# A change to a kernel

A Trainium2 kernel in Tile for eight cores. Each change is traced through the code before it is run; then its result is given, and at the end why.

## The reference

~~~python
import numpy as np
import jax
import jax.numpy as jnp
def _softmax(x, axis=-1):
    return jax.nn.softmax(x, axis=axis)
def _gelu(x):
    return jax.nn.gelu(x, approximate=True)
def _silu(x):
    return jax.nn.silu(x)
def _sigmoid(x):
    return jax.nn.sigmoid(x)
def _layernorm(x, axis=-1, eps=1e-05):
    m = jnp.mean(x, axis=axis, keepdims=True)
    v = jnp.var(x, axis=axis, keepdims=True)
    return (x - m) / jnp.sqrt(v + eps)
def _scatter_add(tgt, idx, src, axis=0):
    return tgt.at[idx].add(src)
def _segment_sum(src, seg, n):
    return jax.ops.segment_sum(src, seg, n)
kernel_name = 'mk_seq_postln_d1_jaxref_r8_7db3f8'
def setup_float32(seed: int=0):
    np.random.seed(seed)
    _w = jnp.asarray
    def _L0_attn_setup():
        import jax, jax.numpy as jnp
        import numpy as np
        N_HEADS = 16
        key = jax.random.key(0)
        ks = jax.random.split(key, 8)
        B, T, D = (2, 256, 128)
        hd, rank = (D // N_HEADS, 32)
        std = 0.02
        inp = {'x': jax.random.normal(ks[0], (B, T, D), jnp.float32), 'Wq': jax.random.normal(ks[1], (D, D), jnp.float32) * std, 'bq': jnp.zeros((D,), jnp.float32), 'Wk': jax.random.normal(ks[2], (D, D), jnp.float32) * std, 'bk': jnp.zeros((D,), jnp.float32), 'Wv': jax.random.normal(ks[3], (D, D), jnp.float32) * std, 'bv': jnp.zeros((D,), jnp.float32), 'Wo': jax.random.normal(ks[4], (D, D), jnp.float32) * std, 'bo': jnp.zeros((D,), jnp.float32), 'U': jnp.linalg.qr(jax.random.normal(ks[5], (hd, rank), jnp.float32))[0], 'V': jnp.linalg.qr(jax.random.normal(ks[6], (hd, rank), jnp.float32))[0]}
        return inp
    _L0_attn_in = _L0_attn_setup()
    def _L0_ffn_setup():
        import jax, jax.numpy as jnp
        import numpy as np
        D_MODEL = 128
        NUM_EXPERTS = 8
        HIDDEN = 512
        TOP_K = 2
        key = jax.random.key(0)
        ks = jax.random.split(key, 6)
        x = jax.random.normal(ks[0], (2, 128, D_MODEL), dtype=jnp.float32)
        gate_w = jax.random.normal(ks[1], (NUM_EXPERTS, D_MODEL), dtype=jnp.float32) * (1.0 / np.sqrt(D_MODEL))
        w1 = jax.random.normal(ks[2], (NUM_EXPERTS, HIDDEN, D_MODEL), dtype=jnp.float32) * (1.0 / np.sqrt(D_MODEL))
        b1 = jax.random.normal(ks[3], (NUM_EXPERTS, HIDDEN), dtype=jnp.float32) * 0.01
        w2 = jax.random.normal(ks[4], (NUM_EXPERTS, D_MODEL, HIDDEN), dtype=jnp.float32) * (1.0 / np.sqrt(HIDDEN))
        b2 = jax.random.normal(ks[5], (NUM_EXPERTS, D_MODEL), dtype=jnp.float32) * 0.01
        return {'x': x, 'gate_w': gate_w, 'w1': w1, 'b1': b1, 'w2': w2, 'b2': b2}
    _L0_ffn_in = _L0_ffn_setup()
    _d = {'L0_attn_x': _L0_attn_in['x'], 'L0_attn_Wq': _L0_attn_in['Wq'], 'L0_attn_bq': _L0_attn_in['bq'], 'L0_attn_Wk': _L0_attn_in['Wk'], 'L0_attn_bk': _L0_attn_in['bk'], 'L0_attn_Wv': _L0_attn_in['Wv'], 'L0_attn_bv': _L0_attn_in['bv'], 'L0_attn_Wo': _L0_attn_in['Wo'], 'L0_attn_bo': _L0_attn_in['bo'], 'L0_attn_U': _L0_attn_in['U'], 'L0_attn_V': _L0_attn_in['V'], 'L0_ffn_gate_w': _L0_ffn_in['gate_w'], 'L0_ffn_w1': _L0_ffn_in['w1'], 'L0_ffn_b1': _L0_ffn_in['b1'], 'L0_ffn_w2': _L0_ffn_in['w2'], 'L0_ffn_b2': _L0_ffn_in['b2']}
    _x0 = _d['L0_attn_x']
    _d['L0_attn_x'] = jax.random.normal(jax.random.fold_in(jax.random.key(0), 1), (16, 512, 128), dtype=_x0.dtype)
    del _x0
    return _d
def reference_float32(L0_attn_x, L0_attn_Wq, L0_attn_bq, L0_attn_Wk, L0_attn_bk, L0_attn_Wv, L0_attn_bv, L0_attn_Wo, L0_attn_bo, L0_attn_U, L0_attn_V, L0_ffn_gate_w, L0_ffn_w1, L0_ffn_b1, L0_ffn_w2, L0_ffn_b2):
    def _L0_attn_ref(x, Wq, bq, Wk, bk, Wv, bv, Wo, bo, U, V):
        import jax, jax.numpy as jnp
        import numpy as np
        N_HEADS = 16
        B, T, D = x.shape
        H = N_HEADS
        hd = D // H
        rank = V.shape[1]
        q = (x @ Wq.T + bq).reshape(B, T, H, hd).transpose(0, 2, 1, 3)
        k = (x @ Wk.T + bk).reshape(B, T, H, hd).transpose(0, 2, 1, 3)
        v = (x @ Wv.T + bv).reshape(B, T, H, hd).transpose(0, 2, 1, 3)
        zq = q @ V
        zk = k @ V
        zv = v @ V
        att = jnp.einsum('bhqr,bhkr->bhqk', zq, zk) / jnp.sqrt(jnp.float32(max(rank, 1)))
        att = jax.nn.softmax(att, axis=-1)
        y_r = jnp.einsum('bhqk,bhkr->bhqr', att, zv)
        y = y_r @ U.T
        y = y.transpose(0, 2, 1, 3).reshape(B, T, D)
        return y @ Wo.T + bo
    def _L0_ffn_ref(x, gate_w, w1, b1, w2, b2):
        import jax, jax.numpy as jnp
        import numpy as np
        D_MODEL = 128
        NUM_EXPERTS = 8
        HIDDEN = 512
        TOP_K = 2
        B, S, D = x.shape
        xf = x.reshape(-1, D)
        T = xf.shape[0]
        gate_logits = xf @ gate_w.T
        gate_probs = jax.nn.softmax(gate_logits, axis=-1)
        topk_scores, topk_idx = jax.lax.top_k(gate_probs, TOP_K)
        topk_scores = topk_scores / jnp.sum(topk_scores, axis=-1, keepdims=True)
        combine = jnp.zeros((T, NUM_EXPERTS), dtype=x.dtype)
        combine = combine.at[jnp.arange(T)[:, None], topk_idx].set(topk_scores)
        h = jax.nn.relu(jnp.einsum('td,ehd->teh', xf, w1) + b1)
        expert_out = jnp.einsum('teh,edh->ted', h, w2) + b2
        out = jnp.einsum('ted,te->td', expert_out, combine)
        return out.reshape(B, S, D)
    x = L0_attn_x
    x = _layernorm(x + _L0_attn_ref(x, L0_attn_Wq, L0_attn_bq, L0_attn_Wk, L0_attn_bk, L0_attn_Wv, L0_attn_bv, L0_attn_Wo, L0_attn_bo, L0_attn_U, L0_attn_V), axis=-1)
    x = _layernorm(x + _L0_ffn_ref(x, L0_ffn_gate_w, L0_ffn_w1, L0_ffn_b1, L0_ffn_w2, L0_ffn_b2), axis=-1)
    return x
_drawn_inputs = setup_float32
def setup_float32(seed=0):
    import zlib
    import numpy as np
    out = dict(_drawn_inputs(seed))
    spreads = {'L0_attn_bq': (0.0, 0.8),
     'L0_attn_bk': (0.0, 0.8),
     'L0_attn_bv': (0.0, 0.1),
     'L0_attn_bo': (0.0, 0.1)}
    factors = {'L0_attn_Wq': 8.0,
     'L0_attn_Wk': 8.0,
     'L0_attn_Wv': 3.771,
     'L0_ffn_b1': 8.0,
     'L0_ffn_b2': 8.0}
    for name, (base, spread) in spreads.items():
        noise = np.random.default_rng([zlib.crc32(name.encode()), seed]).standard_normal(out[name].shape)
        drawn = base * np.exp(spread * noise) if base else spread * noise
        out[name] = jnp.asarray(drawn.astype(out[name].dtype))
    for name, factor in factors.items():
        out[name] = (out[name] * factor).astype(out[name].dtype)
    return out
def setup_inputs():
    return {k: jnp.asarray(v).astype(jnp.bfloat16) for k, v in setup_float32(0).items()}
def reference(**inputs):
    out = reference_float32(**{k: v.astype(jnp.float32) for k, v in inputs.items()})
    return jax.tree.map(lambda v: v.astype(jnp.bfloat16), out)
~~~

## The kernel

This version passes the check below.

~~~python
import contextlib
import math
import numpy as np
from concourse import bass, mybir
F32 = mybir.dt.float32
BF16 = mybir.dt.bfloat16
U32 = mybir.dt.uint32
ACT = mybir.ActivationFunctionType
OP = mybir.AluOpType
AX = mybir.AxisListType
ET = mybir.EngineType
H = 16
T = 512
D = 128
NB = 2
E = 8
HID = 512
EPS = 1e-5
BETA = 0.125
CHUNKS = [(0, 0, 256), (0, 256, 256), (1, 0, 256), (1, 256, 256)]
PSUM_BUFS = {"s": 7, "o": 1}
CLS = {'b': 5, 'h': 3, 'm': 2}
BURST = 3
COMB = (0, -1)
RACT = 0
RSTD_POOL = False
WARM_COLS = 6600
TICK = 3.413
LAT = 0.2
LOOK = 0.25
R_LO = 1e-35
R_HI = 1e30
SAFE = 70.0
def input_shard_spec():
    return {"L0_attn_x": (("core_a", "core_b", "hbm"), None, None)}
class Buf:
    def __init__(self, tag, cap, make, cls=None):
        self.tag, self.cap, self.make, self.cls = tag, cap, make, cls
        self.users = []
        self.tile = None
        self.up = False
    def __getitem__(self, i):
        return self.tile[i]
class Op:
    def __init__(self, idx, engs, fn, prio, after):
        self.idx, self.engs, self.fn, self.prio, self.after = idx, engs, fn, prio, after
        self.deps = set()
        self.bufs = []
        self.cols = 0
        self.done = None
class Planner:
    def __init__(self):
        self.ops = []
        self.w = {}
        self.r = {}
    def add(self, engs, fn, reads=(), writes=(), prio=50.0, after=0.0):
        op = Op(len(self.ops), engs, fn, prio, after)
        for k in list(reads) + list(writes):
            if isinstance(k, Buf):
                op.bufs.append(k)
                k.users.append(op)
        for k in reads:
            if k in self.w:
                op.deps.update(self.w[k])
            self.r.setdefault(k, []).append(op)
        for k in writes:
            if k in self.r and self.r[k]:
                op.deps.update(o for o in self.r[k] if o is not op)
                self.w[k] = [op]
                self.r[k] = []
            else:
                op.deps.update(self.w.get(k, []))
                self.w.setdefault(k, [])
                self.w[k] = self.w[k] + [op]
        op.deps.discard(op)
        self.ops.append(op)
        return op
    def plan(self, filler):
        free = {}
        t_eng = {"PE": 0.0, "DVE": 0.0, "ACT": 0.0, "POOL": 0.0, "SP": 0.0}
        pend = {o.idx: o for o in self.ops}
        slots = {}
        order = []
        live = []
        hist = []
        t = 0.0
        def release(now):
            for b in list(live):
                if all(u.done is not None and u.done + LAT * 0.5 <= now for u in b.users):
                    live.remove(b)
                    slots[b.tag] = slots.get(b.tag, 0) - 1
                    if b.cls:
                        slots[b.cls] = slots.get(b.cls, 0) - 1
        while pend:
            release(t)
            progress = True
            while progress:
                progress = False
                for eng in t_eng:
                    if t_eng[eng] > t + 1e-9:
                        continue
                    best = None
                    soon = False
                    if eng == "ACT" and LOOK > 0:
                        for o in pend.values():
                            if o.prio < 2 and eng in o.engs and all(d.done is not None and d.done + LAT < t + LOOK for d in o.deps):
                                soon = True
                                break
                    for o in pend.values():
                        if eng not in o.engs or o.after > t:
                            continue
                        if soon and len(o.engs) > 1 and o.prio > 5:
                            continue
                        ok = True
                        for d in o.deps:
                            if d.done is None:
                                ok = False
                                break
                            lat = 0.06 if d.eng == eng and eng != "PE" else (0.0 if d.eng == eng else LAT)
                            if d.done + lat > t + 1e-9:
                                ok = False
                                break
                        if not ok:
                            continue
                        need = {}
                        caps = {}
                        for b in o.bufs:
                            if not b.up:
                                need[b.tag] = need.get(b.tag, 0) + 1
                                caps[b.tag] = b.cap
                                if b.cls:
                                    need[b.cls] = need.get(b.cls, 0) + 1
                                    caps[b.cls] = CLS[b.cls]
                        if any(slots.get(k, 0) + n > caps[k] for k, n in need.items()):
                            continue
                        key = (o.prio + o.engs[eng][1], o.idx)
                        if best is None or key < best[0]:
                            best = (key, o)
                    if best is None and eng == "PE" and pend:
                        recent = sum(p.cols for p in hist if p.done > t - TICK)
                        if recent < WARM_COLS:
                            o = filler()
                            if slots.get(o.bufs[0].tag, 0) < o.bufs[0].cap - 1 and slots.get("h", 0) < CLS["h"]:
                                o.idx = -1
                                best = (None, o)
                    if best is not None:
                        o = best[1]
                        if eng == "PE":
                            hist.append(o)
                        for b in o.bufs:
                            if not b.up:
                                b.up = True
                                slots[b.tag] = slots.get(b.tag, 0) + 1
                                if b.cls:
                                    slots[b.cls] = slots.get(b.cls, 0) + 1
                                live.append(b)
                        o.eng = eng
                        o.done = t + o.engs[eng][0]
                        t_eng[eng] = o.done
                        pend.pop(o.idx, None)
                        order.append(o)
                        progress = True
            cand = [v for v in t_eng.values() if v > t + 1e-9]
            for o in self.ops + hist:
                if o.done is not None:
                    for v in (o.done, o.done + 0.06, o.done + LAT * 0.5, o.done + LAT):
                        if v > t + 1e-9 and v < t + 3:
                            cand.append(v)
                elif o.after > t:
                    cand.append(o.after)
            assert cand, "planner stuck: %d left" % len(pend)
            t = min(cand) + 1e-6
        self.total = max(o.done for o in self.ops)
        return order
def kernel(tc, ins, outs):
    nc = tc.nc
    V, S, G, PE = nc.vector, nc.scalar, nc.gpsimd, nc.tensor
    x = ins["L0_attn_x"]
    out = outs[0]
    bfnp = mybir.dt.np(BF16) if hasattr(mybir.dt, "np") else __import__("ml_dtypes").bfloat16
    eye = np.eye(128, dtype=np.float32)
    hm = (np.arange(128)[:, None] // 8 == np.arange(16)[None, :]).astype(np.float32)
    amat = eye - 1.0 / 128.0
    bmat = np.full((128, 128), BETA, np.float32)
    cb_d = nc.inline_tensor(np.concatenate([eye, amat, bmat, hm], axis=1).astype(bfnp), name="cstb")
    io = np.tile(np.arange(8, dtype=np.float32)[None, :], (128, 2))
    epsc = np.full((128, 1), EPS, np.float32)
    r32 = np.arange(128)[:, None] % 32
    ko = ((r32 == 8) | (r32 == 9)).astype(np.float32)
    k8 = (r32 == 8).astype(np.float32) * SAFE
    cst_d = nc.inline_tensor(np.concatenate([io, epsc, ko, k8], axis=1), name="cst")
    spr = np.zeros((128, 4, 128), np.float32)
    for h in range(16):
        spr[h, h // 4, 32 * (h % 4) + 8] = -1.0
    spr_d = nc.inline_tensor(spr.reshape(128, 512).astype(bfnp), name="spr")
    sel = np.zeros((128, 17, 128), np.float32)
    sel[0, 16, :] = 1.0
    for e in range(8):
        sel[e, e, :] = 1.0 / (128.0 * BETA)
        sel[e, 8 + e, :] = 1.0
    sel_d = nc.inline_tensor(sel.reshape(128, 17 * 128).astype(bfnp), name="sel")
    NC = len(CHUNKS)
    with contextlib.ExitStack() as es:
        const = es.enter_context(tc.tile_pool(name="const", bufs=1))
        work = es.enter_context(tc.tile_pool(name="work", bufs=2))
        ps = es.enter_context(tc.psum_pool(name="ps", bufs=2))
        S.preload_act_table_set("natural_log_exp_and_others")
        xT = [const.tile([128, 1, T], BF16, name=f"xT{b}") for b in range(NB)]
        wq = const.tile([128, D], BF16, name="wq")
        wk = const.tile([128, D], BF16, name="wk")
        wv = const.tile([128, D], BF16, name="wv")
        wo = const.tile([128, D], BF16, name="wo")
        vt = const.tile([8, 8], BF16, name="vt")
        ut = const.tile([8, 8], BF16, name="ut")
        cs = const.tile([128, 19], F32, name="cs")
        cb = const.tile([128, 400], BF16, name="cb")
        selb = const.tile([128, 17, 128], BF16, name="selb")
        sprb = const.tile([128, 4, 128], BF16, name="sprb")
        bq = const.tile([128, 1], BF16, name="bq")
        bv = const.tile([128, 1], BF16, name="bv")
        bo = const.tile([128, D], BF16, name="bo")
        G.memset(bo[:], 0.0)
        gw = const.tile([E, D], BF16, name="gw")
        b1 = const.tile([128, HID], BF16, name="b1")
        G.memset(b1[:], 0.0)
        b2 = const.tile([128, D], BF16, name="b2")
        G.memset(b2[:], 0.0)
        xr = [const.tile([128, nq // 128, D], BF16, name=f"xr{i}") for i, (_, _, nq) in enumerate(CHUNKS)]
        w1T = [const.tile([128, 1, HID], BF16, name=f"w1T{e}") for e in range(E)]
        w2T = [const.tile([128, 4, D], BF16, name=f"w2T{e}") for e in range(E)]
        nc.sync.dma_start(out=cb[:], in_=cb_d[:, :])
        nc.scalar.dma_start(out=wk[:], in_=ins["L0_attn_Wk"][:, :])
        nc.scalar.dma_start(out=wq[:], in_=ins["L0_attn_Wq"][:, :])
        with nc.allow_non_contiguous_dma(reason="tiny"):
            nc.gpsimd.dma_start(out=vt[:], in_=ins["L0_attn_V"][:, :].rearrange("i r -> r i"))
        for b in range(NB):
            nc.sync.dma_start_transpose(out=xT[b][:], in_=x[b, :, :])
        nc.gpsimd.dma_start(out=cs[:], in_=cst_d[:, :])
        nc.gpsimd.dma_start(out=bq[:], in_=ins["L0_attn_bq"][:].unsqueeze(1))
        nc.gpsimd.dma_start(out=sprb[:], in_=spr_d[:, :].rearrange("k (g m) -> k g m", g=4))
        with nc.allow_non_contiguous_dma(reason="tiny"):
            nc.gpsimd.dma_start(out=ut[:], in_=ins["L0_attn_U"][:, :].rearrange("i r -> r i"))
        nc.sync.dma_start(out=wv[:], in_=ins["L0_attn_Wv"][:, :])
        nc.sync.dma_start(out=wo[:], in_=ins["L0_attn_Wo"][:, :])
        nc.gpsimd.dma_start(out=bv[:], in_=ins["L0_attn_bv"][:].unsqueeze(1))
        nc.gpsimd.dma_start(out=b1[0:8, :], in_=ins["L0_ffn_b1"][:, :])
        nc.gpsimd.dma_start(out=selb[:], in_=sel_d[:, :].rearrange("k (e m) -> k e m", e=17))
        nc.gpsimd.dma_start(out=bo[0:1, :], in_=ins["L0_attn_bo"][:].unsqueeze(0))
        for i, (b, q0, nq) in enumerate(CHUNKS):
            nc.gpsimd.dma_start(out=xr[i][:], in_=x[b, q0 : q0 + nq, :].rearrange("(p t) d -> p t d", t=nq // 128))
        nc.gpsimd.dma_start(out=gw[:], in_=ins["L0_ffn_gate_w"][:, :])
        nc.gpsimd.dma_start(out=b2[0:8, :], in_=ins["L0_ffn_b2"][:, :])
        for e in range(E):
            nc.sync.dma_start_transpose(out=w1T[e][:], in_=ins["L0_ffn_w1"][e, :, :])
        for e in range(E):
            nc.sync.dma_start_transpose(out=w2T[e][:], in_=ins["L0_ffn_w2"][e, :, :])
        identb = cb[:, 0:128]
        amatb = cb[:, 128:256]
        betab = cb[:, 256:384]
        hmask = cb[:, 384:400]
        io8 = cs[:, 0:16].rearrange("p (t e) -> p t e", e=8)
        epsb = cs[:, 16:17]
        kone = cs[:, 17:18]
        k8 = cs[:, 18:19]
        gq = const.tile([128, H, 32], BF16, name="gq")
        gk = const.tile([128, H, 32], BF16, name="gk")
        zz = const.tile([128, 512], BF16, name="zz")
        V.memset(zz[:], 0.0)
        V.memset(gk[:], 0.0)
        V.memset(gq[:], 0.0)
        va = [const.tile([128, 4, H, 9], BF16, name=f"va{b}") for b in range(NB)]
        for b in range(NB):
            V.memset(va[b][:, :, :, 8:9], 1.0)
        V.tensor_copy(out=gk[:, :, 0:8], in_=cb[:, 0:128].rearrange("p (h i) -> p h i", i=8))
        def warm(n, m=512):
            for _ in range(n):
                uidw[0] += 1
                wt = ps.tile([128, 512], F32, name=f"wt{uidw[0]}", tag="s", bufs=PSUM_BUFS["s"])
                PE.matmul(wt[:, 0:m], lhsT=zz[:, 0:128], rhs=zz[:, 0:m], start=True, stop=True)
        uidw = [0]
        warm(5)
        warm(3, 128)
        vr = const.tile([8, 16, 8], BF16, name="vr")
        V.tensor_copy(out=vr[:], in_=vt[:].unsqueeze(1).to_broadcast([8, 16, 8]))
        mp = ps.tile([128, 16], F32, name="mp", tag="s", bufs=PSUM_BUFS["s"])
        PE.matmul(mp[:, 0:8], lhsT=vr[:].rearrange("r a i -> r (a i)"), rhs=vt[:], start=True, stop=True)
        msb = const.tile([128, 16], F32, name="msb")
        V.tensor_scalar(out=msb[:, 0:8], in0=mp[:, 0:8], scalar1=1.0 / math.sqrt(8.0), scalar2=None, op0=OP.mult)
        V.tensor_tensor(
            out=gq[:, :, 0:8],
            in0=msb[:, 0:8].unsqueeze(1).to_broadcast([128, 16, 8]),
            in1=hmask.unsqueeze(2).to_broadcast([128, 16, 8]),
            op=OP.mult,
        )
        gv = const.tile([128, H, 8], BF16, name="gv")
        gqf = gq[:].rearrange("p h i -> p (h i)")
        gkf = gk[:].rearrange("p h i -> p (h i)")
        gvf = gv[:].rearrange("p h i -> p (h i)")
        wqT = const.tile([128, 512], BF16, name="wqT")
        wkT = const.tile([128, 512], BF16, name="wkT")
        wqU = const.tile([128, 128], BF16, name="wqU")
        wkU = const.tile([128, 128], BF16, name="wkU")
        cmp = lambda t: t[:].rearrange("p (h i) -> p h i", i=32)[:, :, 0:8]
        p2 = ps.tile([128, 512], F32, name="p2", tag="s", bufs=PSUM_BUFS["s"])
        PE.matmul(p2[:], lhsT=wk[:], rhs=gkf, start=True, stop=True)
        warm(2, 256)
        V.tensor_copy(out=wkU[:], in_=cmp(p2))
        S.copy(out=wkT[:], in_=p2[:])
        p1 = ps.tile([128, 512], F32, name="p1", tag="s", bufs=PSUM_BUFS["s"])
        PE.matmul(p1[:], lhsT=wq[:], rhs=gqf, start=True, stop=True)
        V.tensor_copy(out=wqU[:], in_=cmp(p1))
        V.tensor_copy(out=wqT[:], in_=p1[:])
        gqc = const.tile([128, H, 8], BF16, name="gqc")
        V.tensor_tensor(
            out=gqc[:],
            in0=msb[:, 0:8].unsqueeze(1).to_broadcast([128, 16, 8]),
            in1=hmask.unsqueeze(2).to_broadcast([128, 16, 8]),
            op=OP.mult,
        )
        pb = ps.tile([128, 16], F32, name="pb", tag="s", bufs=PSUM_BUFS["s"])
        for g in range(4):
            PE.matmul(pb[:, g : g + 1], lhsT=gqf[:, g * 128 : (g + 1) * 128], rhs=bq[:], start=True, stop=True)
        PE.matmul(pb[:, 4:5], lhsT=gqc[:].rearrange("p h i -> p (h i)"), rhs=bq[:], start=True, stop=True)
        warm(4, 256)
        bqk = const.tile([128, 4], F32, name="bqk")
        bqu = const.tile([128, 1], F32, name="bqu")
        V.tensor_tensor(out=bqk[:], in0=pb[:, 0:4], in1=k8.to_broadcast([128, 4]), op=OP.add)
        V.tensor_copy(out=bqu[:], in_=pb[:, 4:5])
        nrm = const.tile([16, NB, 2], F32, name="nrm")
        nrp = const.tile([16, NB], F32, name="nrp")
        shp = const.tile([128, NB], BF16, name="shp")
        V.memset(shp[:], 0.0)
        bqs = [const.tile([128, 4], F32, name=f"bqs{b}") for b in range(NB)]
        wvT = const.tile([128, D], BF16, name="wvT")
        woT = const.tile([128, D], BF16, name="woT")
        cvec = const.tile([128, D], BF16, name="cvec")
        V.memset(cvec[:], 0.0)
        cbz = [const.tile([128, 2, 128], BF16, name=f"cbz{i}") for i in range(NC)]
        for i in range(NC):
            G.memset(cbz[i][:], 0.0)
        gT = const.tile([128, E], BF16, name="gT")
        gsum = const.tile([128, E], F32, name="gsum")
        bvs = const.tile([128, 1], BF16, name="bvs")
        w1p = [const.tile([128, HID], BF16, name=f"w1p{e}") for e in range(E)]
        ysb = [const.tile([128, nq // 128, H, 8], BF16, name=f"y{i}") for i, (_, _, nq) in enumerate(CHUNKS)]
        every = [const.tile([128, 8, nq // 128, D], BF16, name=f"ev{i}") for i, (_, _, nq) in enumerate(CHUNKS)]
        qT = [[const.tile([128, T], BF16, name=f"q{g}{b}") for b in range(NB)] for g in range(4)]
        kT = [[const.tile([128, T], BF16, name=f"k{g}{b}") for b in range(NB)] for g in range(4)]
        rall = const.tile([128, 8, H], F32, name="rall")
        rok = const.tile([128, 2, 8 * H], F32, name="rok")
        okc = const.tile([128, 1], F32, name="okc")
        okall = const.tile([128, 8, 1], F32, name="okall")
        okb = const.tile([128, 1], BF16, name="okb")
        flag = const.tile([1, 1], mybir.dt.int32, name="flag")
        P = Planner()
        uid = [0]
        def psb(cls, shape, dt=F32):
            tag = "o" if cls == "o" else "s"
            uid[0] += 1
            nm = f"p_{cls}{uid[0]}"
            return Buf(tag, PSUM_BUFS[tag], lambda: ps.tile(shape, dt, name=nm, tag=tag, bufs=PSUM_BUFS[tag]), None if cls == "o" else cls)
        def sbb(tag, shape, dt, bufs):
            uid[0] += 1
            nm = f"s_{tag}{uid[0]}"
            return Buf(tag, bufs, lambda: work.tile(shape, dt, name=nm, tag=tag, bufs=bufs))
        def pe(dur, fn, reads, writes, prio, after=0.0, cols=None):
            o = P.add({"PE": (dur, 0)}, lambda e: fn(), reads, writes, prio, after)
            o.cols = dur / MM if cols is None else cols
            return o
        def dve(dur, fn, reads, writes, prio, after=0.0):
            return P.add({"DVE": (dur, 0)}, lambda e: fn(), reads, writes, prio, after)
        def act(dur, fn, reads, writes, prio, after=0.0):
            return P.add({"ACT": (dur, 0)}, lambda e: fn(), reads, writes, prio, after)
        def pool(dur, fn, reads, writes, prio, after=0.0):
            return P.add({"POOL": (dur, 0)}, lambda e: fn(), reads, writes, prio, after)
        def copy_any(dst, src, n, reads, writes, prio, after=0.0, bias=None):
            def f(e):
                if e == "ACT":
                    if bias is None:
                        S.copy(out=dst(), in_=src())
                    else:
                        S.activation(out=dst(), in_=src(), func=ACT.Identity, bias=bias)
                elif bias is None:
                    V.tensor_copy(out=dst(), in_=src())
                else:
                    V.tensor_scalar(out=dst(), in0=src(), scalar1=bias, scalar2=None, op0=OP.add)
            ex = 0.0 if bias is None else 0.06
            P.add({"DVE": (n / 960 + 0.065 + ex, 0), "ACT": (n / 1200 + 0.055 + ex, 5)}, f, reads, writes, prio, after)
        MM = 1 / 1950.0
        def proj(g, b, prio):
            pk = psb("h", [128, 512])
            pe(512 * MM, lambda: PE.matmul(pk[:], lhsT=wkT[:, g * 128 : (g + 1) * 128], rhs=xT[b][:, 0, :], start=True, stop=True), [], [pk], prio)
            copy_any(lambda: kT[g][b][:], lambda: pk[:], 512, [pk], [("k", g, b)], prio, bias=kone)
            pq = psb("h", [128, 512])
            pe(512 * MM, lambda: PE.matmul(pq[:], lhsT=wqT[:, g * 128 : (g + 1) * 128], rhs=xT[b][:, 0, :], start=True, stop=True), [], [pq], prio)
            copy_any(lambda: qT[g][b][:], lambda: pq[:], 512, [pq, ("sh", b)], [("q", g, b)], prio, bias=bqs[b][:, g : g + 1])
        def bound(b, prio):
            sq = sbb("sq", [128, 2, T], BF16, 1)
            for i, w in enumerate((wqU, wkU)):
                pu = psb("h", [128, T])
                pe(512 * MM, lambda pu=pu, w=w: PE.matmul(pu[:], lhsT=w[:], rhs=xT[b][:, 0, :], start=True, stop=True), [], [pu], prio)
                if i == 0:
                    act(0.571, lambda pu=pu: S.activation(out=sq[:, 0, :], in_=pu[:], func=ACT.Square, bias=bqu[:]), [pu], [sq], prio)
                else:
                    act(0.478, lambda pu=pu: S.activation(out=sq[:, 1, :], in_=pu[:], func=ACT.Square), [pu], [sq], prio)
            for i in range(2):
                pn = psb("m", [16, T])
                pe(512 * MM, lambda pn=pn, i=i: PE.matmul(pn[:], lhsT=hmask, rhs=sq[:, i, :], start=True, stop=True), [sq], [pn], prio)
                dve(0.6, lambda pn=pn, i=i: V.tensor_reduce(out=nrm[:, b, i : i + 1], in_=pn[:], axis=AX.X, op=OP.max), [pn], [("nrm", b)], prio)
            def pr():
                V.scalar_tensor_tensor(
                    out=nrp[:, b : b + 1], in0=nrm[:, b, 0:1], scalar=0.5 / SAFE, in1=nrm[:, b, 1:2], op0=OP.mult, op1=OP.mult,
                )
                V.tensor_scalar(out=shp[0:16, b : b + 1], in0=nrp[:, b : b + 1], scalar1=0.5 * SAFE, scalar2=SAFE, op0=OP.add, op1=OP.max)
            dve(0.15, pr, [("nrm", b)], [("shp", b)], prio)
            pp = psb("m", [128, 4])
            def sp():
                for g in range(4):
                    PE.matmul(pp[:, g : g + 1], lhsT=sprb[:, g, :], rhs=shp[:, b : b + 1], start=True, stop=True)
            pe(0.1, sp, [("shp", b)], [pp], prio)
            dve(0.07, lambda: V.tensor_tensor(out=bqs[b][:], in0=pp[:], in1=bqk[:], op=OP.add), [pp], [("sh", b)], prio)
        def setup_v(prio):
            pm_ = psb("m", [128, 8])
            pe(0.03, lambda: PE.matmul(pm_[:], lhsT=vr[:].rearrange("r a i -> r (a i)"), rhs=ut[:], start=True, stop=True), [], [pm_], prio)
            def gvs():
                V.tensor_copy(out=msb[:, 8:16], in_=pm_[:])
                V.tensor_tensor(
                    out=gv[:],
                    in0=msb[:, 8:16].unsqueeze(1).to_broadcast([128, 16, 8]),
                    in1=hmask.unsqueeze(2).to_broadcast([128, 16, 8]),
                    op=OP.mult,
                )
            dve(0.3, gvs, [pm_], ["gv"], prio)
            pv = psb("h", [128, 512])
            def f():
                PE.matmul(pv[:, 0:128], lhsT=wv[:], rhs=gvf, start=True, stop=True)
                PE.matmul(pv[:, 128:256], lhsT=wo[:], rhs=identb, start=True, stop=True)
            pe(256 * MM, f, ["gv"], [pv], prio)
            dve(0.2, lambda: V.tensor_copy(out=wvT[:], in_=pv[:, 0:128]), [pv], ["wvT"], prio)
            dve(0.2, lambda: V.tensor_copy(out=woT[:], in_=pv[:, 128:256]), [pv], ["woT"], prio)
        def vproj(b, prio):
            pvv = psb("h", [128, 512])
            def f():
                for kt in range(4):
                    PE.matmul(pvv[:, kt * 128 : (kt + 1) * 128], lhsT=xT[b][:, 0, kt * 128 : (kt + 1) * 128], rhs=wvT[:], start=True, stop=True)
            pe(512 * MM, f, ["wvT"], [pvv], prio)
            dve(0.6, lambda: V.tensor_copy(out=va[b][:, :, :, 0:8], in_=pvv[:].rearrange("p (k h i) -> p k h i", k=4, i=8)), [pvv], [("va", b)], prio)
        def setup_rest(prio):
            pb2 = psb("m", [128, 16])
            pe(0.03, lambda: PE.matmul(pb2[:, 0:1], lhsT=gvf, rhs=bv[:], start=True, stop=True), ["gv"], [pb2], prio, 3.0)
            dve(0.07, lambda: V.tensor_copy(out=bvs[:], in_=pb2[:, 0:1]), [pb2], ["bvs"], prio)
            pc = psb("m", [1, 128])
            pe(128 * MM, lambda: PE.matmul(pc[:], lhsT=bvs[:], rhs=woT[:], start=True, stop=True), ["bvs", "woT"], [pc], prio)
            dve(0.2, lambda: V.tensor_copy(out=cvec[0:1, :], in_=pc[:]), [pc], ["cvec"], prio)
            pg = psb("m", [128, 16], BF16)
            pe(0.03, lambda: PE.transpose(pg[:, 0:8], in_=gw[:], identity=identb[0:8, 0:8]), [], [pg], prio, 6.0)
            dve(0.07, lambda: V.tensor_copy(out=gT[:], in_=pg[:, 0:8]), [pg], ["gT"], prio)
            pg2 = psb("m", [128, 16])
            pe(0.03, lambda: PE.matmul(pg2[:, 0:8], lhsT=betab, rhs=gT[:], start=True, stop=True), ["gT"], [pg2], prio)
            dve(0.07, lambda: V.tensor_copy(out=gsum[:], in_=pg2[:, 0:8]), [pg2], ["gsum"], prio)
        def fold(e, prio):
            pw = psb("h", [128, 512])
            def f():
                PE.matmul(pw[:], lhsT=amatb, rhs=w1T[e][:, 0, :], start=True, stop=False)
                PE.matmul(pw[:], lhsT=selb[:, e, :], rhs=b1[:], start=False, stop=True)
            pe(1024 * MM, f, [], [pw], prio, 2.0 + 1.2 * e)
            copy_any(lambda: w1p[e][:], lambda: pw[:], 512, [pw], [("w1p", e)], prio)
        w2ops = []
        def attention():
            units = []
            pts = {}
            lastb = []
            for ci, (b, q0, nq) in enumerate(CHUNKS):
                ktn = T // nq
                for g in range(4):
                    pts[ci, g] = sbb(f"pt{nq}", [128, 4, 4, nq], BF16, 3)
                    for k0 in range(0, 4, ktn):
                        for hh in range(4):
                            units.append((ci, g, k0, hh))
            for i in range(0, len(units), BURST):
                us = units[i : i + BURST]
                pr = 1.0 + i * 0.0001
                ss = [psb("b", [128, T // CHUNKS[u[0]][2], CHUNKS[u[0]][2]]) for u in us]
                def burst(us=us, ss=ss):
                    for kk in range(max(T // CHUNKS[u[0]][2] for u in us)):
                        for (ci, g, k0, hh), sb_ in zip(us, ss):
                            b, q0, nq = CHUNKS[ci]
                            if kk >= T // nq:
                                continue
                            sl = slice(32 * hh, 32 * hh + 32)
                            kt = k0 + kk
                            PE.matmul(
                                sb_[:, kk, :], lhsT=kT[g][b][sl, kt * 128 : (kt + 1) * 128],
                                rhs=qT[g][b][sl, q0 : q0 + nq].rearrange("c (p t) -> c t p", t=nq // 128),
                                start=True, stop=True,
                            )
                rd = []
                for u in us:
                    rd += [("k", u[1], CHUNKS[u[0]][0]), ("q", u[1], CHUNKS[u[0]][0])]
                bo_ = pe(0.48, burst, rd, ss, pr, cols=128 * len(us))
                if lastb:
                    bo_.deps.add(lastb[-1])
                lastb.append(bo_)
                for (ci, g, k0, hh), sb_ in zip(us, ss):
                    nq = CHUNKS[ci][2]
                    ktn = T // nq
                    pt = pts[ci, g]
                    def ex(sb_=sb_, pt=pt, hh=hh, k0=k0, ktn=ktn):
                        S.activation(out=pt[:, hh, k0 : k0 + ktn, :], in_=sb_[:], func=ACT.Exp)
                    act(0.478, ex, [sb_], [pt, ("pt", ci, g, hh)], pr)
                    if k0 + ktn == 4 and hh == 3:
                        avs(ci, g, pt, 2.0 + i * 0.0001)
        def check_rows():
            pr = 12.0
            def rng():
                rv = rall[:].rearrange("p t h -> p (t h)")
                V.tensor_scalar(out=rok[:, 0, :], in0=rv, scalar1=R_LO, scalar2=None, op0=OP.is_ge)
                V.tensor_scalar(out=rok[:, 1, :], in0=rv, scalar1=R_HI, scalar2=None, op0=OP.is_le)
                V.tensor_reduce(out=okc[:], in_=rok[:].rearrange("p a f -> p (a f)"), axis=AX.X, op=OP.min)
            dve(0.6, rng, ["rall"], ["okc"], pr)
            def share():
                with tc.collective(replica_groups=[list(range(8))], shared_outs=[okall[:]], sems=1) as col:
                    (recv,) = col.sems
                    inc = col.remote_dma_broadcast_einops(okall[:], okc[:], remote_sem=recv, repeat="R p f -> S p R f")
                    col.wait_inc(recv, inc, acquire=[okall[:]])
            P.add({"SP": (4.0, 0)}, lambda e: share(), ["okc"], ["okall"], pr)
            dve(0.1, lambda: V.tensor_reduce(out=okb[:], in_=okall[:].rearrange("p r f -> p (r f)"), axis=AX.X, op=OP.min), ["okall"], ["okb"], pr)
            pf = psb("m", [1, 1])
            pe(0.03, lambda: PE.matmul(pf[:], lhsT=okb[:], rhs=betab[:, 0:1], start=True, stop=True), ["okb"], [pf], pr)
            dve(0.07, lambda: V.tensor_scalar(out=flag[:], in0=pf[:], scalar1=128 * BETA - BETA / 2, scalar2=None, op0=OP.is_lt), [pf], ["flag"], pr)
        def rowmax():
            for b in range(NB):
                for g in range(4):
                    cz = sbb("cz", [128, 4, 128], BF16, 2)
                    dve(0.3, lambda cz=cz: V.memset(cz[:], 0.0), [], [cz], 1.0)
                    for t in range(4):
                        for hh in range(4):
                            sc = psb("b", [128, 512])
                            sl = slice(32 * hh, 32 * hh + 32)
                            def smm(sc=sc, sl=sl, t=t, g=g, b=b):
                                PE.matmul(sc[:], lhsT=qT[g][b][sl, t * 128 : (t + 1) * 128], rhs=kT[g][b][sl, :], start=True, stop=True)
                            pe(0.3, smm, [("q", g, b), ("k", g, b)], [sc], 1.0)
                            def mxr(sc=sc, cz=cz, t=t, hh=hh):
                                V.tensor_reduce(out=cz[:, t, 32 * hh + 9 : 32 * hh + 10], in_=sc[:], axis=AX.X, op=OP.max)
                            dve(0.6, mxr, [sc], [cz], 1.0)
                    ct = psb("m", [128, 4, 128], BF16)
                    def tr(ct=ct, cz=cz):
                        for t in range(4):
                            PE.transpose(ct[:, t, :], in_=cz[:, t, :], identity=identb)
                    pe(0.3, tr, [cz], [ct], 1.0)
                    def sub(ct=ct, g=g, b=b):
                        V.tensor_tensor(out=qT[g][b][:], in0=qT[g][b][:], in1=ct[:].rearrange("p t q -> p (t q)"), op=OP.subtract)
                    dve(0.9, sub, [ct], [("q", g, b), ("k", g, b)], 1.0)
        def avs(ci, g, pt, prio):
            b, q0, nq = CHUNKS[ci]
            nt = nq // 128
            av = psb("m", [128, nt, 4, 9])
            for hh in range(4):
                def avf(hh=hh):
                    for t in range(nt):
                        for kt in range(4):
                            PE.matmul(
                                av[:, t, hh, :], lhsT=pt[:, hh, kt, t * 128 : (t + 1) * 128],
                                rhs=va[b][:, kt, 4 * g + hh, :], start=(kt == 0), stop=(kt == 3),
                            )
                o = pe(0.025 * 4 * nt, avf, [("pt", ci, g, hh), ("va", b)], [("avw", ci, g, hh)], prio, cols=36 * nt)
                for bb in (pt, av):
                    o.bufs.append(bb)
                    bb.users.append(o)
                P.w.setdefault(av, []).append(o)
            def norm():
                r = rall[:, sum(c[2] for c in CHUNKS[:ci]) // 128 : sum(c[2] for c in CHUNKS[: ci + 1]) // 128, 4 * g : 4 * g + 4]
                V.tensor_scalar(out=r, in0=av[:, :, :, 8], scalar1=1e-36, scalar2=None, op0=OP.max)
                V.reciprocal(out=r, in_=r)
                V.tensor_tensor(
                    out=ysb[ci][:, :, 4 * g : 4 * g + 4, :], in0=av[:, :, :, 0:8],
                    in1=r.unsqueeze(3).to_broadcast([128, nt, 4, 8]), op=OP.mult,
                )
            dve(0.42, norm, [av], [("y", ci), "rall"], 2.0)
        def ln_ops(z, nt, nm, zk, mv, rs, prio):
            def st():
                st_ = work.tile([128, nt, 6], F32, name="st" + nm, tag="st")
                for t in range(nt):
                    V.bn_stats(out=st_[:, t, :], in_=z()[:, t, :])
                for t in range(nt):
                    V.bn_aggr(out=mv[:, t, :], in_=st_[:, t, :])
            dve(0.3 * nt + 0.1, st, [zk], [mv], prio)
            lv = sbb("lv", [128, nt], F32, 3) if not RSTD_POOL else None
            if RSTD_POOL:
                pool(0.45, lambda: G.tensor_scalar(out=rs[:], in0=mv[:, :, 1], scalar1=EPS, scalar2=-0.5, op0=OP.add, op1=OP.pow), [mv], [rs], prio)
            else:
                act(0.1, lambda: S.activation(out=lv[:], in_=mv[:, :, 1], func=ACT.Ln, bias=epsb), [mv], [lv], prio - 20)
                act(0.1, lambda: S.activation(out=rs[:], in_=lv[:], func=ACT.Exp, scale=-0.5), [lv], [rs], prio - 20)
        def post(ci):
            b, q0, nq = CHUNKS[ci]
            nt = nq // 128
            tail = ci == NC - 1
            last = ci in [k % NC for k in COMB]
            pr = 10.0 + ci
            f1 = lambda n: n * nt / 960 + 0.065
            yp = psb("m", [128, nt, 128], BF16)
            def tr():
                for t in range(nt):
                    PE.transpose(yp[:, t, :], in_=ysb[ci][:, t].rearrange("p h i -> p (h i)"), identity=identb)
            pe(128 * nt * MM, tr, [("y", ci)], [yp], pr)
            yT = sbb("yT", [128, nt, 128], BF16, 2)
            dve(f1(128), lambda: V.tensor_copy(out=yT[:], in_=yp[:]), [yp], [yT], pr)
            z = psb("m", [128, nt, D])
            def wof():
                for t in range(nt):
                    PE.matmul(z[:, t, :], lhsT=yT[:, t, :], rhs=woT[:], start=True, stop=False)
                    PE.matmul(z[:, t, :], lhsT=identb, rhs=xr[ci][:, t, :], start=False, stop=False)
                    PE.matmul(z[:, t, :], lhsT=selb[:, 16, :], rhs=bo[:], start=False, stop=False)
                    PE.matmul(z[:, t, :], lhsT=selb[:, 16, :], rhs=cvec[:], start=False, stop=True)
            pe(512 * nt * MM, wof, [yT, "woT", "cvec"], [z], pr)
            mv = sbb("mv", [128, nt, 2], F32, 3)
            rs = sbb("rs", [128, nt], F32, 3)
            ln_ops(lambda: z, nt, f"a{ci}", z, mv, rs, pr)
            x1 = sbb("x1", [128, nt, D], F32, 2)
            def ap1():
                for t in range(nt):
                    V.tensor_scalar(
                        out=x1[:, t, :], in0=z[:, t, :], scalar1=mv[:, t, 0:1], scalar2=rs[:, t : t + 1],
                        op0=OP.subtract, op1=OP.mult,
                    )
            dve(0.25 * nt, ap1, [z, mv, rs], [x1], pr)
            xh = sbb("xh", [128, nt, D], BF16, 2)
            xl = sbb("xl", [128, nt, D], BF16, 2)
            dve(0.2 * nt / 2 + 0.06, lambda: V.tensor_scalar(out=xh[:], in0=x1[:], scalar1=BETA, scalar2=None, op0=OP.add), [x1], [xh], pr)
            dve(f1(128), lambda: V.scalar_tensor_tensor(out=xl[:], in0=x1[:], scalar=BETA, in1=xh[:], op0=OP.add, op1=OP.subtract), [x1, xh], [xl], pr + 0.4)
            xt = sbb("xt", [128, nt, 128], BF16, 2)
            xtl = sbb("xtl", [128, nt, 128], BF16, 2)
            for src, dst, pp in ((xh, xt, pr), (xl, xtl, pr + 0.4)):
                tp = psb("m", [128, nt, 128], BF16)
                def trx(src=src, tp=tp):
                    for t in range(nt):
                        PE.transpose(tp[:, t, :], in_=src[:, t, :], identity=identb)
                pe(128 * nt * MM, trx, [src], [tp], pp)
                dve(f1(128), lambda dst=dst, tp=tp: V.tensor_copy(out=dst[:], in_=tp[:]), [tp], [dst], pp)
            lg = psb("m", [128, nt, E])
            def lgf():
                for t in range(nt):
                    PE.matmul(lg[:, t, :], lhsT=xt[:, t, :], rhs=gT[:], start=True, stop=False)
                    PE.matmul(lg[:, t, :], lhsT=xtl[:, t, :], rhs=gT[:], start=False, stop=True)
            pq = pr + 0.5
            pe(0.05 * nt, lgf, [xt, xtl, "gT"], [lg], pq)
            c = sbb("c", [128, nt, E], F32, 2)
            cbf = cbz[ci]
            ls = sbb("ls", [128, nt, E], F32, 2)
            dve(0.09, lambda: V.tensor_tensor(out=ls[:], in0=lg[:], in1=gsum[:].unsqueeze(1).to_broadcast([128, nt, E]), op=OP.subtract), [lg, "gsum"], [ls], pq)
            mx = sbb("mx", [128, nt, 8], F32, 2)
            ix = sbb("ix", [128, nt, 8], U32, 2)
            def mxf():
                for t in range(nt):
                    V.max(out=mx[:, t, :], in_=ls[:, t, :])
            dve(0.08 * nt, mxf, [ls], [mx], pq)
            def mxi():
                for t in range(nt):
                    V.max_index(out=ix[:, t, :], in_max=mx[:, t, :], in_values=ls[:, t, :])
            d2 = sbb("d2", [128, nt], F32, 2)
            dve(0.07, lambda: V.tensor_tensor(out=d2[:], in0=mx[:, :, 1], in1=mx[:, :, 0], op=OP.subtract), [mx], [d2], pq)
            dve(0.08 * nt, mxi, [ls, mx], [ix], pq)
            e2 = sbb("e2", [128, nt], F32, 2)
            act(0.1, lambda: S.activation(out=e2[:], in_=d2[:], func=ACT.Exp), [d2], [e2], pq - 20)
            ixf = sbb("ixf", [128, nt, 2], F32, 2)
            dve(0.07, lambda: V.tensor_copy(out=ixf[:], in_=ix[:, :, 0:2]), [ix], [ixf], pq)
            pw = sbb("pw", [128, 2, nt], F32, 2)
            cc = [sbb(f"cc{i}", [128, nt, E], F32, 2) for i in range(2)]
            def pwf():
                den = work.tile([128, nt], F32, name=f"den{ci}", tag="den")
                V.tensor_scalar(out=den[:], in0=e2[:], scalar1=1.0, scalar2=None, op0=OP.add)
                V.reciprocal(out=pw[:, 0, :], in_=den[:])
                V.tensor_tensor(out=pw[:, 1, :], in0=e2[:], in1=pw[:, 0, :], op=OP.mult)
            dve(0.45, pwf, [e2], [pw], pq)
            for i in range(2):
                dve(0.09, lambda i=i: V.tensor_tensor(out=cc[i][:], in0=io8[:, 0:nt, :], in1=ixf[:, :, i : i + 1].to_broadcast([128, nt, E]), op=OP.is_equal), [ixf], [cc[i]], pq)
            for i in range(2):
                dve(0.09, lambda i=i: V.tensor_tensor(out=cc[i][:], in0=cc[i][:], in1=pw[:, i, :].unsqueeze(2).to_broadcast([128, nt, E]), op=OP.mult), [cc[i], pw], [cc[i]], pq)
            dve(0.09, lambda: V.tensor_tensor(out=c[:], in0=cc[0][:], in1=cc[1][:], op=OP.add), [cc[0], cc[1]], [c], pq)
            dve(0.08, lambda: V.tensor_copy(out=cbf[:, 0:nt, 0:8], in_=c[:]), [c], [("cbf", ci)], pq)
            ctp = psb("m", [128, nt, 128], BF16)
            def ctf():
                for t in range(nt):
                    PE.transpose(ctp[:, t, :], in_=cbf[:, t, :], identity=identb)
            pe(0.07 * nt, ctf, [("cbf", ci)], [ctp], pq)
            cT = sbb("cT", [128, nt, 128], BF16, 2)
            dve(f1(128), lambda: V.tensor_copy(out=cT[:], in_=ctp[:]), [ctp], [cT], pq)
            cn = T // nq
            pm = 20.0 + ci
            xflat = lambda tl: tl[:].rearrange("d t p -> d (t p)")
            if last:
                bp = psb("m", [128, nt, D])
                def bpf():
                    for t in range(nt):
                        PE.matmul(bp[:, t, :], lhsT=cT[:, t, :], rhs=b2[:], start=True, stop=True)
                pe(128 * nt * MM, bpf, [cT], [bp], pq)
                acc = sbb("acc", [128, nt, D], F32, 2)
                dve(f1(128), lambda: V.tensor_tensor(out=acc[:], in0=bp[:], in1=x1[:], op=OP.add), [bp, x1], [acc], pq)
            else:
                acc = psb("o", [128, nt, D])
                def init():
                    for t in range(nt):
                        PE.matmul(acc[:, t, :], lhsT=identb, rhs=xh[:, t, :], start=(t == 0), stop=False)
                        PE.matmul(acc[:, t, :], lhsT=identb, rhs=xl[:, t, :], start=False, stop=False)
                        PE.matmul(acc[:, t, :], lhsT=cT[:, t, :], rhs=b2[:], start=False, stop=False)
                pe(384 * nt * MM, init, [cT, xh, xl], [acc], pq)
            for e in range(E):
                hs = sbb(f"hs{nq}", [128, 4, nq], BF16, 4)
                pm2 = pm + e * 0.05
                if last:
                    xe = xt
                else:
                    ne = min(T // nq, 2)
                    if e % ne == 0:
                        xe2 = sbb(f"xe{nq}", [128, ne, nt * 128], BF16, 3)
                        cbp = psb("h", [128, ne, nt * 128])
                        def bcast(cbp=cbp, e=e, ne=ne):
                            for k in range(ne):
                                PE.matmul(cbp[:, k, :], lhsT=selb[:, 8 + e + k, :], rhs=cT[:].rearrange("e t p -> e (t p)"), start=True, stop=True)
                        so = pe(ne * nq * MM, bcast, [cT], [cbp], pm2 - 0.06)
                        if len(w2ops) >= 3:
                            so.deps.add(w2ops[-3])
                        def xcm(cbp=cbp, xe2=xe2, ne=ne):
                            V.tensor_tensor(out=xe2[:], in0=cbp[:], in1=xt[:].rearrange("d t p -> d (t p)").unsqueeze(1).to_broadcast([128, ne, nt * 128]), op=OP.mult)
                        dve(0.6 * ne * nq / 512, xcm, [cbp, xt], [xe2], pm2 - 0.06)
                    xe = (xe2, e % ne)
                for c0 in range(0, 4, cn):
                    hp = psb("b" if tail else "h", [128, cn, nq])
                    wdep = w2ops[-3:-2] if last else []
                    def w1f(hp=hp, c0=c0, e=e, xe=xe):
                        for k in range(cn):
                            c4 = c0 + k
                            PE.matmul(hp[:, k, :], lhsT=w1p[e][:, c4 * 128 : (c4 + 1) * 128], rhs=(xflat(xe) if last else xe[0][:, xe[1], :]), start=True, stop=True)
                    wo1 = pe(512 * MM, w1f, [xe if last else xe[0], ("w1p", e)], [hp], pm2 + 0.04)
                    wo1.deps.update(wdep)
                    def rl(en, hp=hp, hs=hs, c0=c0):
                        if en == "ACT":
                            S.activation(out=hs[:, c0 : c0 + cn, :], in_=hp[:], func=ACT.Relu)
                        else:
                            V.tensor_scalar(out=hs[:, c0 : c0 + cn, :], in0=hp[:], scalar1=0.0, scalar2=None, op0=OP.max)
                    P.add({"DVE": (0.6, 0), "ACT": (0.478, 0)} if ci >= RACT else {"DVE": (0.6, 0)}, rl, [hp], [hs], pm2)
                op_ = psb("o" if ci == 0 and e % 2 else "h", [128, nt, D]) if last else acc
                def w2f(op_=op_, hs=hs, e=e):
                    for t in range(nt):
                        for c4 in range(4):
                            PE.matmul(
                                op_[:, t, :], lhsT=hs[:, c4, t * 128 : (t + 1) * 128], rhs=w2T[e][:, c4, :],
                                start=(last and c4 == 0), stop=(c4 == 3 and (last or (e == E - 1 and t == nt - 1))),
                            )
                w2ops.append(pe(512 * nt * MM, w2f, [hs], [op_], pm2, 10.0 + 1.2 * e))
                if last:
                    def cm(op_=op_, e=e):
                        for t in range(nt):
                            V.scalar_tensor_tensor(
                                out=acc[:, t, :], in0=op_[:, t, :], scalar=c[:, t, e : e + 1], in1=acc[:, t, :],
                                op0=OP.mult, op1=OP.add,
                            )
                    dve(0.263 * nt, cm, [op_, c, acc], [acc], pm2 - 0.03)
            mv2 = sbb("mv", [128, nt, 2], F32, 3)
            rs2 = sbb("rs", [128, nt], F32, 3)
            ln_ops(lambda: acc, nt, f"b{ci}", acc, mv2, rs2, pr)
            yo = sbb(f"yo{nq}", [128, nt, D], BF16, 2)
            def ap2():
                for t in range(nt):
                    V.tensor_scalar(
                        out=yo[:, t, :], in0=acc[:, t, :], scalar1=mv2[:, t, 0:1], scalar2=rs2[:, t : t + 1],
                        op0=OP.subtract, op1=OP.mult,
                    )
            dve(0.25 * nt, ap2, [acc, mv2, rs2], [yo], pr)
            def send():
                with tc.collective(replica_groups=[list(range(8))], shared_outs=[every[ci][:]], sems=1) as col:
                    (recv,) = col.sems
                    inc = col.remote_dma_broadcast_einops(every[ci][:], yo[:], remote_sem=recv, repeat="R p t d -> S p R t d")
                    col.wait_inc(recv, inc, acquire=[every[ci][:]])
                ov = out[:, :, :].rearrange("(r b) k d -> b k r d", b=NB)[b, q0 : q0 + nq]
                nc.sync.dma_start(out=ov.rearrange("(p t) r d -> p r t d", t=nt), in_=every[ci][:])
            P.add({"SP": (1.5, 0)}, lambda e: send(), [yo], [], 0)
        bound(0, 0.05)
        proj(0, 0, 0.1)
        setup_v(0.2)
        vproj(0, 0.25)
        for g in range(1, 4):
            proj(g, 0, 0.3 + 0.1 * g)
        setup_rest(6.0)
        bound(1, 5.9)
        for g in range(4):
            proj(g, 1, 6.0 + 0.1 * g)
        vproj(1, 6.5)
        for e in range(E):
            fold(e, 7.0 + 0.1 * e)
        attention()
        check_rows()
        for ci in range(NC):
            post(ci)
        def filler():
            b = psb("h", [128, 128])
            o = Op(-1, {"PE": (128 * MM, 0)}, lambda e: PE.matmul(b[:], lhsT=zz[:, 0:128], rhs=zz[:, 0:128], start=True, stop=True), 0, 0.0)
            o.cols = 128
            o.bufs.append(b)
            b.users.append(o)
            return o
        def emit():
            order = P.plan(filler)
            with tc.manual_schedule(engines={ET.PE, ET.Activation, ET.DVE}):
                for o in order:
                    for bb in o.bufs:
                        if bb.tile is None:
                            bb.tile = bb.make()
                    o.fn(o.eng)
        emit()
        fv = nc.values_load(flag[0:1, 0:1], min_val=0, max_val=1)
        with tc.If(fv != 0, preferred_fallthrough_block=False):
            P = Planner()
            w2ops.clear()
            rowmax()
            attention()
            for ci in range(NC):
                post(ci)
            emit()
~~~

## The check

Each version is built for the chip and then run in the instruction-level simulator with its race detector on. The run must end, and the outputs must be finite and agree with the reference within bounds. A version can fail by a data race, a semaphore race, a deadlock, NaN or inf, wrong values, a read of memory that it has not written, or a refusal by the build. The simulator fills memory that was never written with NaN and refuses most reads of bytes that still belong to an earlier tile. Tile gives a tile its slot at its first write; tiles of one tag take their slots in the order in which the code first writes them, while other ready work may be reordered; a deadlock over slots is found when the kernel is built. The race detector takes semaphore waits and drains, with what follows from them, as order. Queue order serves between TensorE's matmuls and transposes, except in the row-tile case below; on another engine it does not order a compute instruction's write after an earlier compute instruction's read, whatever the distance. It also counts as data races, when nothing orders them, two engines on one PSUM bank and 32-partition quadrant, reads included; two matmuls from different row tiles of one tiling mode into one bank and quadrant; and two Pool instructions in which different Q7 cores both read or both write the same 16 partitions, the cores being counted from each operand's start partition. A wait on an engine's compute instruction covers its earlier compute instructions. Most reads of SBUF or PSUM bytes last written under another tensor's name are refused, padding included.

## Change 1, to the kernel above

~~~diff
--- before.py
+++ after.py
@@ -285,7 +285,7 @@
         mp = ps.tile([128, 16], F32, name="mp", tag="s", bufs=PSUM_BUFS["s"])
         PE.matmul(mp[:, 0:8], lhsT=vr[:].rearrange("r a i -> r (a i)"), rhs=vt[:], start=True, stop=True)
         msb = const.tile([128, 16], F32, name="msb")
-        V.tensor_scalar(out=msb[:, 0:8], in0=mp[:, 0:8], scalar1=1.0 / math.sqrt(8.0), scalar2=None, op0=OP.mult)
+        V.tensor_scalar(out=msb[:, 0:8], in0=mp[:, 0:8], scalar1=6.0 / math.sqrt(8.0), scalar2=None, op0=OP.mult)
         V.tensor_tensor(
             out=gq[:, :, 0:8],
             in0=msb[:, 0:8].unsqueeze(1).to_broadcast([128, 16, 8]),
~~~

### Trace

1. The diff has one hunk. In the `V.tensor_scalar` that evacuates `mp[:, 0:8]` into `msb[:, 0:8]`, `scalar1` goes from `1.0 / math.sqrt(8.0)` = 0.3536 to `6.0 / math.sqrt(8.0)` = 2.1213. It touches PSUM tile `mp` (tag "s") and const tile `msb` [128,16]. Shapes, tags, semaphores and indices stay as they were.

2. Is the operand legal, and are its bytes written? VectorE reads fp32 PSUM and writes fp32 SBUF with an fp32 immediate, as before. `mp[:, 0:8]` is written by the matmul just above under its own name. No instruction is added, so this closes.

3. What does the constant mean? `vt` holds V with `"i r -> r i"`, and `vr` repeats it 16 times, so `mp[8h+i, j]` = (V Vᵀ)[i,j]. In the reference, `qr` of an 8x32 matrix returns an 8x8 Q, so `rank = V.shape[1]` = 8 and the scores are divided by sqrt(8). The kernel must therefore multiply by 0.3536, and 2.1213 is six times too large.

4. Does something divide the 6 out later? `msb[:, 0:8]` feeds `gq` and `gqc`. `gq` makes `p1`, hence `wqT` and `wqU`; `gq` and `gqc` also make `pb`, hence `bqk` and `bqu`. So q's weights and bias both carry 6. The k side uses `gk`, a copy of the identity, and carries no 1/6. The exponential `S.activation(out=pt[...], in_=sb_[:], func=ACT.Exp)` has no scale. Every score is six times the reference's, and nothing cancels it.

5. Could the larger scores overflow to inf? `bound` takes squared norms per head: with N = max|q|²·max|k|², `shp` = max(70, 35 + N/140). By the arithmetic-geometric mean, 35 + N/140 is at least sqrt(N), the Cauchy bound on a score. Row 8 of q gets 70 − shift through `bqk` and `sprb`, against `kone` = 1 in k. N is larger by 36, and the shift follows because `wqU` and `bqu` carry the 6. Exponents stay near or below 70, about 2.5e30, which fits bf16 and fp32; 512 of them sum to about 1.3e33. No inf arises.

6. Could underflow give NaN? Rough sizes: Wq has std 0.16, so q entries have std near 1.8 plus the bias. Before the change N may be of order 1e3, giving shift 70 and offset 0. Afterwards N is about 4e4, the shift a few hundred, and many rows underflow to a zero sum. `norm` clamps with `max` 1e-36, and `reciprocal` gives 1e36, times 0 = 0, finite. `rng` then finds 1e36 > `R_HI` 1e30, so `flag` becomes 1 on all cores after `share`.

7. Does the fallback then run soundly? `rowmax` writes the row maxima to `cz` columns 32hh+9 after a memset, transposes them, and subtracts `ct` from `qT`; row 9 of k is 1 from `kone`. The row's largest exponent becomes about 0, up to bf16 rounding of around 1 at magnitude 256 to 512. Each score matmul of a row tile goes to its own `sc`, so row tiles share no bank. `cz` has two slots and `sc` the "s" slots, planned by a new `Planner`. `every[ci]` is broadcast again through a collective with `shared_outs`. The printed lines show no missing order there, though this branch may be less exercised by the unchanged constant.

8. Does the fallback restore the right softmax? It subtracts a per-row constant, to which softmax is indifferent. The scores still carry the 6, so the temperature is wrong.

9. Is the error large enough to see? Reference scores have a spread near 4; here it is near 24, so rows that mix several keys become nearly one-hot. v has std about 0.85 and Wo scales by about 0.23, so the attention output moves by around 0.1 beside x of std 1. Top-2 gates then flip for some tokens, replacing whole expert outputs, which `b1`, `w1` and `w2` make of order one. That is far above bf16 rounding.

10. Forecast: the fault certain on every schedule is the sixfold score scale, which yields finite but wrong outputs. A fault inside the newly taken fallback branch is only possible, with no line pointing to it.

Verdict before the run: it gives wrong values (chance of passing: 4 in 100).

### Result

The version gave wrong values.

~~~text
AssertionError: relative error 1.720027e-01 > 2e-2
assert 0.17200271823174618 < 0.02
~~~

## Trying a fix

Steps 3 and 4 found this: the relative error 1.720027e-01 against 2e-2 comes from the uncancelled 6 in `scalar1=6.0 / math.sqrt(8.0)`. A repair must supply 1/6 once; both key-side copies of `p2`, `wkT` and `wkU`, keep scores and bound together and leave the larger q.

~~~diff
--- before.py
+++ after.py
@@ -305,6 +305,6 @@
         PE.matmul(p2[:], lhsT=wk[:], rhs=gkf, start=True, stop=True)
         warm(2, 256)
-        V.tensor_copy(out=wkU[:], in_=cmp(p2))
-        S.copy(out=wkT[:], in_=p2[:])
+        V.tensor_scalar(out=wkU[:], in0=cmp(p2), scalar1=1.0 / 6.0, scalar2=None, op0=OP.mult)
+        S.activation(out=wkT[:], in_=p2[:], func=ACT.Identity, scale=1.0 / 6.0)
         p1 = ps.tile([128, 512], F32, name="p1", tag="s", bufs=PSUM_BUFS["s"])
         PE.matmul(p1[:], lhsT=wq[:], rhs=gqf, start=True, stop=True)
~~~

q and its bias carry 6 and k carries 1/6, so each score and the product of norms in `nrp` return to their old size. `kone` is added after the scaling, so rows 8 and 9 of k stay 1. Engines and operands stay the same. The new risk is rounding: Wk was exact in bf16 and Wk/6 is not, and 2.1213 rounds worse in `gq` than 0.3536. That may flip a few gates, but probably stays inside 2e-2. Chance of passing: 86 in 100.

The patched version passed the check.

The run confirms that outputs agree within bounds once k carries 1/6; it was not made on a chip. The patch cures the fault and keeps q six times larger, giving up the exact bf16 copy of Wk in `wkT` and `wkU`. The run prints no error, so the forecast's gate flips stay unmeasured.

## Why change 1 failed

The rule is the reference's own `/ jnp.sqrt(jnp.float32(max(rank, 1)))`: the product of all factors folded into q and k must equal one over the square root of 8. Before the change `msb[:, 0:8]` supplied that factor alone, with `gk` a plain identity. A shift per row leaves a softmax as it is, but a factor on its scores does not. A chip would compute the same wrong temperature.

The trace in hindsight. Steps 3 and 4 decided it, and their cause holds. One sentence of step 4, "Every score is six times the reference's", is too strong: the kernel never loads `L0_attn_bk`, which adds the same amount to all scores of a row, and row 8 of q adds 70 − shift. It is the differences between the scores of a row that are six times the reference's, and the softmax depends only on those. Recounted: 6/sqrt(8) = 2.1213; exp(70) is about 2.5e30, times 512 about 1.3e33; N grows by 36; 35 + N/140 is at least sqrt(N). Steps 6 and 9 rest on estimated magnitudes, and step 7's fallback is argued only from the printed lines. The first result settles that the run ended and that the error is large, but not which branch ran. The patched version's pass bears out the missing 1/6, since the patch edits nothing but that scale and its rounding. It does not test the fallback of step 7: with the scores back at their old size the flag probably stays 0.

To carry over. When a scale constant in a folded weight changes, follow it through every product to the softmax exponent and check that some other line cancels it; a per-row shift or a row-maximum fallback does not.
